# A change to a kernel

A Trainium2 kernel in raw Bass. Each change is traced through the code before it is run; then its result is given, and at the end why.

## The inputs

The reference program's inputs, by name, type and shape:

~~~text
x: float32 [6250, 256]
src: int32 [200000]
dst: int32 [200000]
edge_weight: float32 [200000]
L0_gnn_weight: float32 [256, 256]
L0_gnn_bias: float32 [256]
L0_mix_Wq: float32 [256, 256]
L0_mix_bq: float32 [256]
L0_mix_Wk: float32 [256, 256]
L0_mix_bk: float32 [256]
L0_mix_Wv: float32 [256, 256]
L0_mix_bv: float32 [256]
L0_mix_Wo: float32 [256, 256]
L0_mix_bo: float32 [256]
L0_mix_W1: float32 [256, 1024]
L0_mix_b1: float32 [1024]
L0_mix_W2: float32 [1024, 256]
L0_mix_b2: float32 [256]
L0_mix_ln1_g: float32 [256]
L0_mix_ln1_b: float32 [256]
L0_mix_ln2_g: float32 [256]
L0_mix_ln2_b: float32 [256]
L0_ffn_gamma: float32 [256]
L0_ffn_beta: float32 [256]
L0_ffn_Wr: float32 [256, 8]
L0_ffn_br: float32 [8]
L0_ffn_W1: float32 [8, 256, 512]
L0_ffn_b1: float32 [8, 512]
L0_ffn_W2: float32 [8, 512, 256]
L0_ffn_b2: float32 [8, 256]
~~~

## The kernel

This version passes the check below. Parts that the changes do not touch are left out, as marked.

~~~python
import concourse.bass as bass
from concourse import mybir
from contextlib import ExitStack
F32 = mybir.dt.float32
BF16 = mybir.dt.bfloat16
F16 = mybir.dt.float16
F32R = mybir.dt.float32r
I32 = mybir.dt.int32
I16 = mybir.dt.int16
U32 = mybir.dt.uint32
ALU = mybir.AluOpType
ACT = mybir.ActivationFunctionType
# ... lines 13 to 27 left out
NB = -(-N // P)
LASTN = N - (NB - 1) * P
GB = 4
FULL = NB // GB
assert NB == FULL * GB + 1
# ... lines 33 to 42 left out
assert NM <= P
XB = 3
NX = -(-NB // XB)
assert NX <= NQ and NB % XB == 1 and XB <= 3
# ... lines 47 to 50 left out
assert NQ % 2 == 0 and HIS * LOS >= NB and NOWHERE // P >= HIS * LOS
BANKED = 512 // (LOS * CH)
COUNT_BANKS = (4, 5, 7)
assert len(COUNT_BANKS) * BANKED >= NQ and BANKED % 2 == 0
RUN = 16
KP = 120
NF = 4
RECW = NF
MARK = 0x20002000
MARK_HALF = MARK >> 16
LOW_BITS = 0x1FFF9FFF
assert (JT * P + NB * (RUN - 1)) // RUN <= KP
DUP = JT - 1
HIGHS = 129 * RUN
assert HIGHS + KP * RUN < 4096
ROOM = STREAMS * (RUN - 1)
SPLIT = 4
assert BATCH % SPLIT == 0
HALF = 8
UNITS = HALF // 2
NW = -(-(NE + NB * ROOM) // (2 * P)) * 2
STEPS_G = -(-(NW + NB - 1) // HALF)
NG = STEPS_G * HALF
NW = max(NW, NG - NB)
NW += NW % 2
WPAIRS = NW // 2
RINGW = 32
RPAIRS = RINGW // 2
FREED_LAG = 12
HOTS = 3
AHEAD_HOT = HOTS - 1
AHEAD_LOW = AHEAD_HOT + 1
WIN = 8
NWIN = -(-STEPS_G // WIN)
NPART = 4
WT = WIN * HALF
FIRST = 2 * HALF
PARTS = 4
PART = WT // PARTS
assert FIRST == PART
NSLOT = NG * P
LOADS = -(-NG // P)
NGP = LOADS * P
RAW_G = 4
assert NGP // NPART <= 512 and WPAIRS <= 2 * 394  and NB <= P
assert NGP % NPART == 0
ZERO_DMAS = 14
assert NSLOT * RECW % (P * ZERO_DMAS) == 0
ZW0 = NSLOT * RECW // (P * ZERO_DMAS)
DUMP = 2048
ZEROS = 512
UNDER = 26
assert KP * RUN <= DUMP
KV_LAST = (NB - 1) * 5 // 6
BEGIN = KV_LAST + 2
# ... lines 106 to 113 stand in the diff
    return [b for b in range(NB) if kv_step(b) == s]
def local(g, s):
    return s - (BEGIN + g * EVERY)
TOPK = 2
PT = 2 * P
CAP = NB * P + PT
TILES = (TOPK * NB * P + E * (P - 1)) // P
NPAIR = TILES // 2 - E // 2
NSINGLE = max(E, TILES - 2 * NPAIR)
TURNS = NPAIR + NSINGLE
ZW = D + E + 4
TOK = D + E
RING = 5
AHEAD = RING - 1
STEP = 4
LEAD = 4
STEPS = FULL + 2 - LEAD
LAST = STEPS * STEP
ZB = 3
assert TOPK * GB * P == STEP * PT
assert TOPK * GB * P * (STEPS + LEAD - 2) - E * (PT - 1) > PT * (LAST - 1)
assert LAST < NPAIR <= P
LISTED = max(STEP, NPAIR - LAST, NSINGLE)
def width(i):
    return 2 if i < NPAIR else 1
def adds_before(i):
    return 16 * sum(width(n) for n in range(i))
def wait(eng, sem, value, passed=None):
    eng.wait_ge(sem, value)
def wait_apart(eng, sem, value, passed):
    eng.wait_ge(sem, value)
    eng.sem_inc(passed, 1)
class Chain:
    def __init__(self, eng, sem, passed=None):
        self.eng, self.sem, self.k, self.passed = eng, sem, 0, passed
    def __call__(self, ins, apart=False):
        self.k += 1
        ins.then_inc(self.sem, 1)
        (wait_apart if apart else wait)(self.eng, self.sem, self.k, self.passed)
    def later(self, ins):
        self.k += 1
        ins.then_inc(self.sem, 1)
        return self.k
    def settle(self, k):
        wait(self.eng, self.sem, k)
BLANKS = NB + 1
DIGIT = 2048
HALVES = 64
assert BLANKS <= HALVES
def program(nc, x, src, dst, edge_weight, gnn_w, gnn_b, Wq, bq, Wk, bk, Wv, bv, Wo, bo,
            W1, b1, W2, b2, ln1_g, ln1_b, ln2_g, ln2_b, gamma, beta, Wr, br, eW1, eb1, eW2, eb2, out):
# ... lines 165 to 169 left out
    with ctx:
# ... lines 171 to 270 left out
        dest_i = alloc(early, "dest_i", [P, NG], I32)
# ... lines 272 to 276 left out
        hot = [alloc(early, f"hot{h}", [P, HALF, P]) for h in range(HOTS)]
        is_low = [alloc(early, f"is_low{h}", [P, P, HALF], BF16) for h in range(2)]
        iota_x = alloc(early, "iota_x", [P, P, HALF], BF16)
# ... lines 280 to 310 left out
        lrs = alloc(late, "lrs", [P, 2, GB])
# ... lines 312 to 419 left out
        carried = sem("carried")
# ... lines 421 to 446 left out
        var_t = sem("var_t")
        std_t = sem("std_t")
# ... lines 449 to 500 left out
        def converted(s):
            return 1 if s * HALF < FIRST else s // WIN + 2
        def blocks(g):
            return GB if g < FULL else 1
        def stores_before(g, k):
            return 16 * len(range(k, g + 1, 3))
        def sends_before(g, k):
            return sum(16 * TOPK * blocks(n) for n in range(k, g + 1, ZB))
# ... lines 509 to 514 left out
        def _(sp):
# ... lines 516 to 569 left out
            def load_part(w, part):
                lo, hi = part * PART, min((part + 1) * PART, NG - w * WT)
# ... lines 572 to 576 left out
            def load_groups(c):
                n = min(P, NG - c * P)
# ... lines 579 to 592 left out
            def load_rows(to, a, g, done):
                row = g * (GB * P)
                sp.dma_start(to[:, 0:blocks(g), :], a[row:row + blocks(g) * P, :].rearrange("(t p) d -> p t d", p=P)).then_inc(done, 16)
# ... lines 596 to 600 left out
            for k in range(WPAIRS):
# ... lines 602 to 604 left out
                if 0 <= n < WPAIRS - RPAIRS:
                    if n % HALF == 0:
                        _, upto = nc.values_load_multi_w_load_instructions(
                            dest_i[32:33, n:n + HALF], [mybir.EngineType.SP], min_val=1, max_val=NG,
                            skip_runtime_bounds_check_because="two windows more than before, and a sum over NB rows of flags that are 0 or 1")
                    sp.wait_ge(summed, upto[n % HALF] & (2 * P * HALF - 1))
# ... lines 611 to 629 left out
            sp.wait_ge(carried, NG)
# ... lines 631 to 662 left out
        def _(pool):
# ... lines 664 to 721 left out
            pool.iota(iota_x[:, :, :], [[1, P], [0, HALF]], base=0, channel_multiplier=0,
# ... lines 723 to 743 left out
            def send(g, first, last):
                pool.wait_ge(place_done, g + 1)
                for n in range(first, min(last, TOPK * blocks(g))):
# ... lines 747 to 788 left out
        def _(pe):
# ... lines 790 to 912 left out
            def merge(c, to):
                n, m = min(P, NG - c * P), min(P, NW - c * P)
# ... lines 915 to 917 left out
                if more:
                    n = min(P, NG - (c + 1) * P)
# ... lines 920 to 936 left out
            def sum_half(s):
                o = s % HOTS
                _, slot = nc.values_load_multi_w_load_instructions(
                    dest_i[96:97, s * HALF:(s + 1) * HALF], [mybir.EngineType.PE], min_val=0, max_val=RINGW - 1,
                    skip_runtime_bounds_check_because="five bits of a window's number")
                _, upto = nc.values_load_multi_w_load_instructions(
                    dest_i[64:65, s * HALF:(s + 1) * HALF], [mybir.EngineType.PE], min_val=1, max_val=NW,
                    skip_runtime_bounds_check_because="a unit's number less the blocks ahead of it, of which each has a unit")
                pe.wait_ge(hot_done, s + 1)
                for q in range(UNITS):
                    pe.wait_ge(landed, upto[q * 2 + 1] & (2 * P * HALF - 1))
                    if s:
                        pe.wait_ge(carried, (s - 1) * HALF + (q + 1) * 2)
# ... lines 950 to 954 left out
            def turn_keys(g):
# ... lines 956 to 959 left out
                transposes(blocks(g), xn, (4, 5), ktr_done)
# ... lines 961 to 1024 left out
            def turned(g, nb):
                pe.wait_ge(z_done, g + 1)
                for c in range(KC):
                    for j in range(nb):
                        last = pe.transpose(ps[4 + c][:, j * P:(j + 1) * P], zx[g % ZB][:, j, c * P:(c + 1) * P], ident[:, :])
                last.then_inc(zt_done, 1)
# ... lines 1031 to 1036 left out
                last.then_inc(logit_done, 1)
            def ranked(g, nb):
                pe.wait_ge(mask_done, g + 1)
                row = either[:, 0:nb, :].rearrange("p t e -> p (t e)")
                pe.matmul(ps[7][:, 0:nb * E], lhsT=tri_l[:, :], rhs=row, start=True, stop=True)
                pe.matmul(ps[7][:, GB * E:(GB + nb) * E], lhsT=ones[:, :], rhs=row, start=True, stop=True).then_inc(rank_done, 1)
            for s in range(STEPS_G):
                sum_half(s)
                for b in kv_at(s):
                    key_value(b)
                    if b % GB == 1:
                        merge(b // GB + 1, ps[4])
                    if b % GB == GB - 1:
                        turn_keys(b // GB + 1)
                    if b:
                        accumulate(b - 1)
                if s == KV_LAST + 1:
                    accumulate(NB - 1)
                    pe.matmul(ps[7][:, 0:2 * (P + 4)], lhsT=ones[:, :], rhs=nought[:, 0:2 * (P + 4)],
                              start=False, stop=True).then_inc(kvacc_done, 1)
                for g in range(FULL + 1):
                    l, nb = local(g, s), blocks(g)
                    if l == 9 or l == 10:
                        hidden(g, nb, range((l - 9) * 4, (l - 8) * 4))
                    if l == 11:
                        for j in range(min(2, nb)):
                            contracted(g, j, nb)
                    if l == 12:
                        for j in range(2, nb):
                            contracted(g, j, nb)
                    if l == -1:
                        pe.wait_ge(xn2_done, g + 1)
                        if g:
                            pe.wait_ge(relu_done, g * FC)
                        else:
                            pe.wait_ge(ktrc_done, FULL + 1)
                        transposes(nb, xn, (4, 5), tr2_done)
                    if l == 0:
                        query(g, nb)
                    if l == 2:
                        attention(g, nb, g)
                    if l == 5:
                        projected(g, nb)
                    if l == 8:
                        pe.wait_ge(h1_done, g + 1)
                        transposes(nb, h1, (6, 7), trh_done)
                if s == HEAD + 1:
                    pe.wait_ge(late_in, 16 * LATE_DMAS)
                    turned(0, GB)
                    routes(0, GB)
            pe.wait_ge(const_l, 1)
# ... lines 1088 to 1095 stand in the diff
            routes(3, GB)
            ranked(3, GB)
            def tz(i):
                pe.wait_ge(zt_in[i % RING], 16 * (i // RING + 1))
                pe.wait_ge(ztt_done, i)
                for c in range(KC):
                    for t in range(width(i)):
                        last = pe.transpose(ps[0][:, c * PT + t * P:c * PT + (t + 1) * P], zt[i % RING][:, t, c * P:(c + 1) * P], ident[:, :])
                last.then_inc(tz_done, 1)
            def up(i):
                q = i % 2
                if i % STEP == 0 and i <= LAST:
                    pe.wait_ge(map_done, i // STEP + 1)
                e = pe.value_load(expert_i[0:1, i:i + 1], min_val=0, max_val=E - 1)
                pe.wait_ge(w1_done, i + 1)
                pe.wait_ge(ztt_done, i + 1)
                for half in range(2):
                    if i:
                        pe.wait_ge(gelu_done, (i - 1) * 2 + half + 1)
                    for f in range(2 * half, 2 * half + 2):
                        for c in range(KC):
                            last = pe.matmul(ps[1 + half][:, f % 2 * PT:f % 2 * PT + width(i) * P],
                                             lhsT=w1_sel[q][:, c * H + f * P:c * H + (f + 1) * P],
                                             rhs=zt_t[q][:, c, 0:width(i) * P], start=(c == 0), stop=(c == KC - 1))
                    last.then_inc(up_done, 1)
                return e
            def down(i, e):
                q = i % 2
                pe.wait_ge(gelu_done, i * 2 + 2)
                pe.wait_ge(y_done, i)
                for t in range(width(i)):
                    for f in range(HC):
                        last = pe.matmul(ps[3][:, t * D:(t + 1) * D], lhsT=h_t[q][:, f, t * P:(t + 1) * P],
                                         rhs=w_all[:, ds(e, 1), 1, f * D:(f + 1) * D].rearrange("p e n -> p (e n)"),
                                         start=(f == 0), stop=(f == HC - 1))
                last.then_inc(down_done, 1)
            pe.wait_ge(weights_in, 32 * E)
            tz(0)
            for i in range(TURNS + 1):
                k, j, n = i // STEP, i % STEP, i // STEP + LEAD
                if i < TURNS:
                    e = up(i)
                if i + 1 < TURNS:
                    tz(i + 1)
                if j == 2 and n <= FULL:
                    routes(n, blocks(n))
                if i:
                    down(i - 1, before_e)
                if j == 1 and n <= FULL:
                    turned(n, blocks(n))
                if j == 3 and n <= FULL:
                    ranked(n, blocks(n))
                before_e = e
        @block.scalar
        def _(act):
# ... lines 1151 to 1203 left out
            def deviate(n):
# ... lines 1205 to 1220 left out
                act.activation(rstd[:, b:b + nb], total[:, 1, 0:nb], ACT.Sqrt, bias=eps_col[:, 0:1], scale=1.0 / D).then_inc(std_done, 1)
# ... lines 1222 to 1251 left out
                if q < NX:
                    copy_turned(q)
                if q + 1 < NX:
                    deviate(q + 1)
                if q:
                    pack(q - 1, 1)
                if q < NX:
                    take(q)
            pack(NQ - 1, 0)
            pack(NQ - 1, 1)
            def weigh_edges(s):
                a, h, o = s // WIN % 2, s % 2, s % HOTS
                act.wait_ge(is_low_done, s + 1)
                act.wait_ge(conv_done, converted(s))
                if s >= HOTS:
                    act.wait_ge(summed, (s - HOTS + 1) * HALF)
                for k in range(HALF):
                    col = s % WIN * HALF + k
                    last = act.activation(hot[o][:, k, :], is_low[h][:, :, k], ACT.Copy, scale=t_w[a][:, col:col + 1])
                last.then_inc(hot_done, 1)
            def keys(b):
                if b >= 2:
                    act.wait_ge(acc_done, b - 1)
                act.wait_ge(kraw_done, b + 1)
                act.activation(vaug[:, b % 2, :, 0:P], ps[6][:, D:2 * D].rearrange("p (c e) -> p c e", c=KC), ACT.Copy).then_inc(v_read, 1)
                act.activation(kneg[:, b % 2, :], kraw[:, b % 2, :], ACT.Exp)
                act.activation(krelu[:, b % 2, :], kraw[:, b % 2, :], ACT.Relu).then_inc(kexp_done, 1)
            def load_x(to, g, nb, done):
                if nb == GB:
                    act.dma_start(to[:, :, :], x[ds(g * (GB * P), GB * P), :].rearrange("(t p) d -> p t d", p=P)).then_inc(done, 16)
                else:
                    act.dma_start(to[0:LASTN, 0, :], x[FULL * GB * P:N, :]).then_inc(done, 16)
            def load_part(w, part):
                lo, hi = part * PART, min((part + 1) * PART, NG - w * WT)
                act.wait_ge(conv_done, w)
                if lo < hi:
                    act.dma_start(raws[w % 2][:, lo:hi, :], table[:, w * WT + lo:w * WT + hi, :]).then_inc(raw_in[w % 2], 16)
            def load_groups(c):
                n = min(P, NG - c * P)
                act.wait_ge(dense_ready, c - RAW_G + 1)
                act.dma_start(raw_g[c % RAW_G][0:n, :, :].rearrange("g r c -> g (r c)"),
                              groups[c * P:c * P + n, :]).then_inc(raw_g_in[c // 2 % 2], 16)
            def load_rows(to, a, g, done):
                row = g * (GB * P)
                act.dma_start(to[:, 0:blocks(g), :], a[row:row + blocks(g) * P, :].rearrange("(t p) d -> p t d", p=P)).then_inc(done, 16)
            def store_resid(g):
                row = g * (GB * P)
                act.wait_ge(mix_done, g + 1)
                act.dma_start(resid[row:row + blocks(g) * P, :].rearrange("(t p) d -> p t d", p=P),
                              fin[:, 0:blocks(g), :]).then_inc(resid_stored, 16)
            def load_expert(e):
# ... lines 1303 to 1308 stand in the diff
                for g in range(3):
                    load_rows(y[g], resid, g, y_in[g])
                for k, a in enumerate((gamma, beta)):
                    act.dma_start(lrow_b[:, k, :], a.partition_broadcast(P)).then_inc(late_in, 16)
                act.dma_start(br_b[:, :], br.partition_broadcast(P)).then_inc(late_in, 16)
                act.dma_start(router_f[:, :, :], Wr.rearrange("(c p) n -> p c n", p=P)).then_inc(late_in, 16)
            def first_experts():
                act.wait_ge(fin_read, FULL + 1)
                for e in EARLY:
                    load_expert(e)
            load_groups(RAW_G)
            load_groups(RAW_G + 1)
            copy_transposed(0, GB, (4, 5), ktr_done, xnT, ktrc_done)
            act.wait_ge(kxn_done, 1)
            load_x(xa, 1, GB, xa_in)
            for s in range(AHEAD_HOT):
                weigh_edges(s)
            for s in range(STEPS_G):
                if s + AHEAD_HOT < STEPS_G:
                    weigh_edges(s + AHEAD_HOT)
                for b in kv_at(s):
                    keys(b)
                    if b % GB == GB - 1:
                        copy_transposed(b // GB + 1, blocks(b // GB + 1), (4, 5), ktr_done, xnT, ktrc_done)
                for g in range(FULL + 1):
                    l, nb = local(g, s), blocks(g)
                    if l == 9 or l == 10:
                        for f in range((l - 9) * 4, (l - 8) * 4):
                            act.wait_ge(ff1_done, g * FC + (f + 1))
                            act.activation(uT[:, f, 0:nb * P], ps[4 + f % 2][:, 0:nb * P], ACT.Relu,
                                           bias=b1_col[:, f:f + 1]).then_inc(relu_done, 1)
                    if l == -1:
                        copy_transposed(g, nb, (4, 5), tr2_done, xnT, trc2_done)
                    if l == 1:
                        for hh in range(KC):
                            act.wait_ge(qneg_done, g * KC + (hh + 1))
                            act.activation(qneg[:, hh, 0:nb * P], qneg[:, hh, 0:nb * P], ACT.Exp).then_inc(qexp_done, 1)
                    if l == 6:
                        act.wait_ge(var1_done, g + 1)
                        act.activation(grs[:, 0:nb], gmv[:, 0:nb, 1], ACT.Sqrt, bias=eps_col[:, 0:1]).then_inc(std1_done, 1)
                    if l == 8:
                        copy_transposed(g, nb, (6, 7), trh_done, hT, trhc_done)
                    if l == 14:
                        act.wait_ge(var2_done, g + 1)
                        act.activation(frs[:, 0:nb], fmv[:, 0:nb, 1], ACT.Sqrt, bias=eps_col[:, 0:1]).then_inc(std2_done, 1)
                for b in kv_at(s):
                    if b % GB == 2 and b // GB + 2 <= FULL:
                        act.wait_ge(kxn_done, b // GB + 2)
                        load_x(xa, b // GB + 2, blocks(b // GB + 2), xa_in)
                    if b % GB == 2 and b // GB + 2 == FULL + 1:
                        act.wait_ge(kxn_done, FULL + 1)
                        load_x(xa, 0, GB, xa_in)
                    if b % GB == 3 and b // GB + 2 + RAW_G < LOADS:
                        load_groups(b // GB + 2 + RAW_G)
                if 2 <= s % WIN < 2 + PARTS and s // WIN + 2 < NWIN:
                    load_part(s // WIN + 2, s % WIN - 2)
                for g in range(FULL + 1):
                    l = local(g, s)
                    if l == 0 and g == 0:
                        act.wait_ge(dense_done, LOADS)
                        load_x(xf, 0, GB, xf_in)
                    if l == -1:
                        act.wait_ge(xn2_done, g + 1)
                        if g < FULL:
                            load_x(xa, g + 1, blocks(g + 1), xa_in)
# ... lines 1374 to 1382 stand in the diff
                act.wait_ge(zt_done, g + 1)
# ... lines 1384 to 1405 stand in the diff
            def z_turned(i):
                q = i % 2
                act.wait_ge(tz_done, i + 1)
                if i >= 2:
                    act.wait_ge(up_done, (i - 1) * 2)
                act.activation(zt_t[q][:, :, 0:width(i) * P], ps[0][:, :].rearrange("p (c n) -> p c n", c=KC)[:, :, 0:width(i) * P],
                               ACT.Copy).then_inc(ztt_done, 1)
            def gelu(i):
                q = i % 2
                act.wait_ge(picked, i + 1)
                if i >= 2:
                    act.wait_ge(down_done, i - 1)
                for half in range(2):
                    act.wait_ge(up_done, i * 2 + half + 1)
                    for f in range(2 * half, 2 * half + 2):
                        last = act.activation(h_t[q][:, f, 0:width(i) * P], ps[1 + half][:, f % 2 * PT:f % 2 * PT + width(i) * P], ACT.Gelu,
                                              bias=b1_sel[q][:, f:f + 1])
                    last.then_inc(gelu_done, 1)
            def take_up(i):
                q = i % 2
                if i % STEP == 0 and i <= LAST:
                    act.wait_ge(map_done, i // STEP + 1)
                e = act.value_load(expert_i[0:1, i:i + 1], min_val=0, max_val=E - 1)
                if i >= 2:
                    act.wait_ge(up_done, (i - 1) * 2)
                act.activation(w1_sel[q][:, :], w_all[:, ds(e, 1), 0, :].rearrange("p e n -> p (e n)"), ACT.Copy).then_inc(w1_done, 1)
            act.wait_ge(weights_in, 32 * E)
            odds(3)
            take_up(0)
            z_turned(0)
            for i in range(TURNS):
                k, j, n = i // STEP, i % STEP, i // STEP + LEAD
                if i + 1 < TURNS:
                    take_up(i + 1)
                gelu(i)
                if i + 1 < TURNS:
                    z_turned(i + 1)
                if i == 0:
                    deviation(LEAD)
                if j == 1 and n <= FULL:
                    turned(n)
                if j == 3 and n <= FULL:
                    odds(n)
                if j == 2 and n < FULL:
                    deviation(n + 1)
        @block.vector
        def _(dve):
            seq = Chain(dve, dve_seq, dve_passed)
            srci, dsti, shifted = [e[:, :].bitcast(I32) for e in (eb, ea, ed)]
            dve.memset(srci[:, EDGE_COLS:ECP], NOWHERE)
# ... lines 1456 to 1635 left out
            def parts_in(w):
                return 16 * sum(1 for v in range(w % 2, w + 1, 2) for part in range(PARTS)
                                if part * PART < NG - v * WT and (v or part * PART >= FIRST))
            def convert(w, lo=0, hi=WT):
                a, n = w % 2, min(hi, NG - w * WT)
# ... lines 1641 to 1658 left out
            def select(s):
# ... lines 1660 to 1662 left out
                col = s % WIN * HALF
                dve.tensor_tensor(out=is_low[h][:, :, :], in0=iota_x[:, :, :],
                                  in1=t_low[a][:, None, col:col + HALF].to_broadcast([P, P, HALF]), op=ALU.is_equal).then_inc(is_low_done, 1)
            def carry_on(s):
                _, where = nc.values_load_multi_w_load_instructions(
                    dest_i[0:1, s * HALF:(s + 1) * HALF], [mybir.EngineType.DVE], min_val=0, max_val=NB,
                    skip_runtime_bounds_check_because="a sum over NB rows of flags that are 0 or 1")
                for q in range(UNITS):
                    for t in range(2):
                        g = s * HALF + q * 2 + t
                        there = R[:, ds(where[q * 2 + t], 1), :].rearrange("p a d -> p (a d)")
                        if g:
                            dve.wait_ge(carried, g)
                        if t == 0:
                            dve.wait_ge(summed, s * HALF + (q + 1) * 2)
                        dve.tensor_tensor(out=there, in0=there, in1=ps[q][:, t * D:(t + 1) * D], op=ALU.add).then_inc(carried, 1)
            def widen_keys(g):
# ... lines 1680 to 1682 left out
                for j in range(blocks(g)):
# ... lines 1684 to 1696 left out
            def widen(n, nb, s):
# ... lines 1698 to 1706 left out
                dve.wait_ge(carried, (s + 1) * HALF)
# ... lines 1708 to 1759 left out
            def choose_rows(c):
                k, n = c % 2, min(P, NG - c * P)
# ... lines 1762 to 1798 left out
            for k in range(NPART):
                lo, hi = k * (NGP // NPART), min((k + 1) * (NGP // NPART), NG)
# ... lines 1801 to 1814 left out
            def read(g):
                k, nb = g % 3, blocks(g)
                dve.wait_ge(y_in[k], 16 * (g // 3 + 1))
                dve.scalar_tensor_tensor(out=y[k][:, 0:nb, :], in0=R[:, g * GB:g * GB + nb, :], scalar=0.0, in1=y[k][:, 0:nb, :],
                                         op0=ALU.max, op1=ALU.add).then_inc(v_done, 1)
            def spread_of(g):
                k, nb = g % 3, blocks(g)
                wait_apart(dve, v_done, g + 1, dve_passed)
                for j in range(nb):
                    last = dve.bn_stats(out=lstats[:, j, :], in_=y[k][:, j, :])
                seq(last, apart=True)
                for j in range(nb):
                    last = dve.bn_aggr(out=lmv[:, g % 2, j, :], in_=lstats[:, j, :])
                seq(last)
                dve.tensor_scalar(out=lrs[:, g % 2, 0:nb], in0=lmv[:, g % 2, 0:nb, 1], scalar1=1.0 + EPS, scalar2=EPS * EPS,
                                  op0=ALU.mult, op1=ALU.add).then_inc(var_t, 1)
            def norm(g):
                nb = blocks(g)
                k, z = g % 2, zx[g % ZB]
                dve.wait_ge(std_t, g + 1)
                seq(dve.reciprocal(out=lrs[:, k, 0:nb], in_=lrs[:, k, 0:nb]))
                if g >= ZB:
                    dve.wait_ge(z_sent[g % ZB], sends_before(g - ZB, g % ZB))
                for j in range(nb):
                    last = dve.scalar_tensor_tensor(out=z[:, j, 0:D], in0=y[g % 3][:, j, :], scalar=lmv[:, k, j, 0:1],
                                                    in1=lrow_b[:, 0, :], op0=ALU.subtract, op1=ALU.mult)
                seq(last)
                for j in range(nb):
                    last = dve.scalar_tensor_tensor(out=z[:, j, 0:D], in0=z[:, j, 0:D], scalar=lrs[:, k, j:j + 1],
                                                    in1=lrow_b[:, 1, :], op0=ALU.mult, op1=ALU.add)
                last.then_inc(z_done, 1)
            def prefer(n):
                nb = blocks(n)
                dve.wait_ge(logit_done, n + 1)
                seq(dve.tensor_tensor(out=logit[:, 0:nb, :], in0=ps[6][:, 0:nb * E].rearrange("p (t e) -> p t e", e=E),
                                      in1=br_b[:, None, :].to_broadcast([P, nb, E]), op=ALU.add), apart=True)
                for j in range(nb):
                    last = dve.max(out=top[:, j, :], in_=logit[:, j, :])
                seq(last, apart=True)
                for j in range(nb):
                    last = dve.max_index(out=topi[:, j, :], in_max=top[:, j, :], in_values=logit[:, j, :])
                seq(last)
                dve.tensor_tensor(out=gw[:, 0:nb, 0], in0=top[:, 0:nb, 1], in1=top[:, 0:nb, 0], op=ALU.subtract).then_inc(gap_done, 1)
            def mark(n):
                nb = blocks(n)
                seq(dve.tensor_copy(out=topf[:, 0:nb, :], in_=topi[:, 0:nb, 0:TOPK]))
                for m in range(TOPK):
                    last = dve.tensor_tensor(out=chosen[:, m, 0:nb, :], in0=iota_row[:, None, 0:E].to_broadcast([P, nb, E]),
                                             in1=topf[:, 0:nb, m:m + 1].to_broadcast([P, nb, E]), op=ALU.is_equal)
                seq(last)
                dve.tensor_tensor(out=either[:, 0:nb, :], in0=chosen[:, 0, 0:nb, :], in1=chosen[:, 1, 0:nb, :],
                                  op=ALU.add).then_inc(mask_done, 1)
            for s in range(STEPS_G):
                if s + AHEAD_LOW < STEPS_G:
                    select(s + AHEAD_LOW)
                if local(FULL, s) == 16:
                    finish(FULL, 1)
                if s == HEAD + 1:
# ... lines 1873 to 1880 stand in the diff
                for b in kv_at(s):
                    keys(b)
                    if b % GB == 0 and b // GB < FULL:
                        widen_keys(b // GB + 1)
                    if b % GB == 1 and b // GB + 2 < LOADS:
                        choose_rows(b // GB + 2)
                    if b % GB == 2:
                        place_dense(b // GB + 1, ps[4])
                    phi(b)
                if s == KV_LAST + 1:
                    close_keys()
                for g in range(FULL + 1):
                    l, nb = local(g, s), blocks(g)
                    if l == 13:
                        dve.wait_ge(ff2_done, g + 1)
                        if g:
                            dve.wait_ge(resid_stored, g * 16)
                        add_halves(nb, fin, h1, 6).then_inc(fin_read, 1)
                    if l == 14:
                        dve.wait_ge(fin_read, g + 1)
                        moments(fin, nb, fmv, var2_done)
                    if l == 17 and g < FULL:
                        finish(g, nb)
                    if l == -2:
                        widen(g, nb, s)
                    if l == 1:
                        queries(g, nb)
                    if l in (3, 4):
                        weigh_heads(g, nb, l - 3)
                    if l == 5:
                        seq(dve.tensor_tensor(out=xn[:, 0:nb, :], in0=xn[:, 0:nb, :], in1=wide(0, nb), op=ALU.add))
                    if l == 6:
                        dve.wait_ge(wo_done, g + 1)
                        seq(add_halves(nb, tmp, xn, 4))
                        moments(tmp, nb, gmv, var1_done)
                    if l == 7:
                        layer_norm(g, nb, tmp, gmv, grs, std1_done, (2, 3), h1).then_inc(h1_done, 1)
                    if l == 9:
                        dve.wait_ge(trh_done, g + 1)
                        dve.tensor_tensor(out=h1[:, 0:nb, :], in0=h1[:, 0:nb, :], in1=wide(1, nb), op=ALU.add)
                if HEAD <= s <= HEAD + 1:
                    dve.wait_ge(carried, (s + 1) * HALF)
                    read(s - HEAD)
                    spread_of(s - HEAD)
            def weigh_shares(n):
                z, nb = zx[n % ZB], blocks(n)
                dve.wait_ge(exp_done, n + 1)
                seq(dve.tensor_scalar(out=gw[:, 0:nb, 2], in0=gw[:, 0:nb, 1], scalar1=1.0, scalar2=None, op0=ALU.add))
                seq(dve.reciprocal(out=gw[:, 0:nb, 2], in_=gw[:, 0:nb, 2]))
                seq(dve.tensor_tensor(out=gw[:, 0:nb, 3], in0=gw[:, 0:nb, 1], in1=gw[:, 0:nb, 2], op=ALU.mult))
                for m in range(TOPK):
# ... lines 1932 to 1936 left out
            def settle(n):
                nb = blocks(n)
# ... lines 1939 to 1945 left out
                    last = dve.tensor_tensor(out=pick[:, m, 0:nb, :], in0=chosen[:, m, 0:nb, :], in1=rowpos[:, 0:nb, :], op=ALU.mult)
                seq(last)
                seq(dve.tensor_reduce(out=posf[:, :, 0:nb], in_=pick[:, :, 0:nb, :], axis=mybir.AxisListType.X, op=ALU.add))
                dve.tensor_copy(out=pos_r[n % ZB][:, :, 0:nb], in_=posf[:, :, 0:nb]).then_inc(place_done, 1)
            def list_pairs(first, last):
                n = last - first
                seq(dve.tensor_tensor(out=filled_i[:, :], in0=run[:, 0, :], in1=first_row[:, :], op=ALU.subtract))
                if last == NPAIR:
                    seq(dve.tensor_scalar(out=tiles_i[:, :], in0=filled_i[:, :], scalar1=float(P - 1), scalar2=None, op0=ALU.add))
                    seq(dve.tensor_scalar(out=tiles_i[:, :], in0=tiles_i[:, :], scalar1=P.bit_length() - 1, scalar2=None,
                                          op0=ALU.logical_shift_right))
                    seq(dve.tensor_scalar(out=filled_i[:, :], in0=tiles_i[:, :], scalar1=1, scalar2=None, op0=ALU.logical_shift_right))
                else:
                    seq(dve.tensor_scalar(out=filled_i[:, :], in0=filled_i[:, :], scalar1=PT.bit_length() - 1, scalar2=None,
                                          op0=ALU.logical_shift_right))
                seq(dve.tensor_tensor_scan(out=ends[:, :], data0=ones[:, 0:E], data1=filled_i[:, :], initial=0.0, op0=ALU.mult, op1=ALU.add))
                seq(dve.tensor_tensor(out=ends[:, :], in0=ends[:, :], in1=taken[:, :], op=ALU.subtract))
                dve.scalar_tensor_tensor(out=taken[:, :], in0=ends[:, :], scalar=float(n), in1=taken[:, :], op0=ALU.min, op1=ALU.add)
                if last < NPAIR:
                    name_tiles(first, n, filled_i, 2).then_inc(map_done, 1)
                else:
                    seq(name_tiles(first, n, filled_i, 2))
                    seq(dve.tensor_tensor_scan(out=ends[:, :], data0=ones[:, 0:E], data1=tiles_i[:, :], initial=0.0,
                                               op0=ALU.mult, op1=ALU.add))
                    seq(dve.scalar_tensor_tensor(out=ends[:, :], in0=taken[:, :], scalar=-2.0, in1=ends[:, :], op0=ALU.mult, op1=ALU.add))
                    name_tiles(NPAIR, NSINGLE, tiles_i, 1).then_inc(map_done, 1)
            def name_tiles(first, n, have, tiles):
                rows_each = tiles * P
                seq(dve.tensor_tensor(out=start[:, :], in0=have[:, :], in1=ends[:, :], op=ALU.subtract))
                seq(dve.scalar_tensor_tensor(out=start[:, :], in0=start[:, :], scalar=float(rows_each), in1=first_row[:, :],
                                             op0=ALU.mult, op1=ALU.add))
                dve.tensor_tensor(out=leap[:, 0:E - 1], in0=start[:, 1:E], in1=start[:, 0:E - 1], op=ALU.subtract)
                seq(dve.tensor_tensor(out=past[:, 0:n, :], in0=iota_row[:, 0:n, None].to_broadcast([P, n, E]),
                                      in1=ends[:, None, :].to_broadcast([P, n, E]), op=ALU.is_ge))
                seq(dve.tensor_reduce(out=count_e[:, 0:n], in_=past[:, 0:n, :], axis=AX, op=ALU.add))
                seq(dve.tensor_tensor(out=past[:, 0:n, :], in0=past[:, 0:n, :], in1=leap[:, None, :].to_broadcast([P, n, E]), op=ALU.mult))
                seq(dve.tensor_reduce(out=hops[:, 0:n], in_=past[:, 0:n, :], axis=AX, op=ALU.add))
                seq(dve.scalar_tensor_tensor(out=hops[:, 0:n], in0=hops[:, 0:n], scalar=start[:, 0:1], in1=step_row[:, tiles - 1, 0:n],
                                             op0=ALU.add, op1=ALU.add))
                dve.tensor_scalar(out=row_i[:, first:first + n], in0=hops[:, 0:n], scalar1=float(E * CAP), scalar2=None, op0=ALU.min)
                return dve.tensor_scalar(out=expert_i[:, first:first + n], in0=count_e[:, 0:n], scalar1=float(E - 1), scalar2=None,
                                         op0=ALU.min)
            def mark_tails():
                seq(dve.tensor_scalar(out=tail_f[:, :], in0=run[:, 0, :], scalar1=part_col[:, 0:1], scalar2=None, op0=ALU.add))
                dve.tensor_copy(out=tail_i[:, :], in_=tail_f[:, :]).then_inc(tail_done, 1)
            dve.wait_ge(const_l, 1)
            for t in range(2):
                dve.tensor_scalar(out=step_row[:, t, :], in0=iota_row[:, 0:LISTED], scalar1=float((t + 1) * P), scalar2=None, op0=ALU.mult)
            dve.memset(taken[:, :], 0.0)
            dve.memset(leap[:, E - 1:E], float(E * CAP))
# ... lines 1996 to 2009 stand in the diff
            spread_of(3)
            prefer(2)
            mark(2)
            weigh_shares(2)
            settle(2)
            list_pairs(0, STEP)
            norm(3)
            prefer(3)
            mark(3)
            def choose(i):
                q = i % 2
                if i % STEP == 0 and i <= LAST:
                    dve.wait_ge(map_done, i // STEP + 1)
                e = dve.value_load(expert_i[0:1, i:i + 1], min_val=0, max_val=E - 1)
                if i >= 2:
                    dve.wait_ge(gelu_done, i * 2 - 2)
                dve.tensor_copy(out=b1_sel[q][:, :], in_=b1_cols[:, ds(e, 1), :].rearrange("p e f -> p (e f)")).then_inc(picked, 1)
                return e
            def weigh(i, e):
                q = i % 2
                dve.wait_ge(down_done, i + 1)
                if i >= 2:
                    dve.wait_ge(y_added, adds_before(i - 1))
                seq(dve.tensor_tensor(out=y_w[q][:, 0:width(i), :], in0=ps[3][:, 0:width(i) * D].rearrange("p (t d) -> p t d", d=D),
                                      in1=b2_b[:, ds(e, 1), :].to_broadcast([P, width(i), D]), op=ALU.add))
                for t in range(width(i)):
                    last = dve.tensor_scalar(out=y_w[q][:, t, :], in0=y_w[q][:, t, :], scalar1=zt[i % RING][:, t, D:D + E][:, ds(e, 1)],
                                             scalar2=None, op0=ALU.mult)
                last.then_inc(y_done, 1)
            dve.wait_ge(cols_in, 16 * (E + 1))
            e = choose(0)
            following = choose(1)
            weigh_shares(3)
            settle(3)
            list_pairs(STEP, 2 * STEP)
            read(LEAD)
            spread_of(LEAD)
            for i in range(TURNS):
                k, j, n = i // STEP, i % STEP, i // STEP + LEAD
                if i:
                    following = choose(i + 1) if i + 1 < TURNS else None
                if j == 0 and n <= FULL:
                    norm(n)
                if j == 1 and n < FULL:
                    read(n + 1)
                    spread_of(n + 1)
                if j == 2 and n <= FULL:
                    prefer(n)
                    mark(n)
                if j == 3 and n <= FULL:
# ... lines 2060 to 2085 left out
~~~

## The check

Each version is built for the chip and then run in the instruction-level simulator with its race detector on. The run must end, and the outputs must be finite and agree with the reference within bounds. A version can fail by a data race, a semaphore race, a deadlock, NaN or inf, wrong values, a read of memory that it has not written, or a refusal by the build. The simulator fills memory that was never written with NaN and refuses most reads of bytes that still belong to an earlier tile.

## Change 1, to the kernel above

~~~diff
--- before.py
+++ after.py
@@ -106,8 +106,8 @@
 EVERY = 12
 LOADED = BEGIN + FULL * EVERY + 12
 assert BEGIN + FULL * EVERY + 16 < STEPS_G
-HEAD = LOADED + 2
-assert HEAD + 3 == STEPS_G and (HEAD + 1) * HALF >= NG - (NB - 2 * GB)
+HEAD = LOADED + 1
+assert HEAD + 4 == STEPS_G and (HEAD + 1) * HALF >= NG - (NB - 3 * GB)
 def kv_step(b):
     return b * 5 // 6
 def kv_at(s):
@@ -1088,8 +1088,8 @@
             ranked(0, GB)
             turned(1, GB)
             routes(1, GB)
+            turned(2, GB)
             ranked(1, GB)
-            turned(2, GB)
             routes(2, GB)
             ranked(2, GB)
             turned(3, GB)
@@ -1303,6 +1303,10 @@
                 for n, (w, chunks) in enumerate(((eW1, KC), (eW2, HC))):
                     act.dma_start(w_all[:, e, n, :].rearrange("p (c n) -> p c n", c=chunks),
                                   w[e, :, :].rearrange("(c p) n -> p c n", p=P)).then_inc(weights_in, 16)
+            def deviation(g):
+                nb = blocks(g)
+                act.wait_ge(var_t, g + 1)
+                act.activation(lrs[:, g % 2, 0:nb], lrs[:, g % 2, 0:nb], ACT.Sqrt).then_inc(std_t, 1)
             def first_rows():
                 act.wait_ge(ff2_done, FULL + 1)
                 act.wait_ge(resid_stored, 16 * FULL)
@@ -1374,9 +1378,11 @@
                     if l == 18 and g < FULL:
                         store_resid(g)
                         load_x(xf, g + 1, blocks(g + 1), xf_in)
-                if s == HEAD - 2:
+                if s == HEAD - 1:
                     first_rows()
                 if s == HEAD:
+                    deviation(0)
+                if s == HEAD + 1:
                     first_experts()
             def turned(g):
                 T = blocks(g) * P
@@ -1384,22 +1390,17 @@
                 for c in range(KC):
                     last = act.activation(zT[:, c, 0:T], ps[4 + c][:, 0:T], ACT.Copy)
                 last.then_inc(ztc_done, 1)
-            def deviation(g):
-                nb = blocks(g)
-                act.wait_ge(var_t, g + 1)
-                act.activation(lrs[:, g % 2, 0:nb], lrs[:, g % 2, 0:nb], ACT.Sqrt).then_inc(std_t, 1)
             def odds(g):
                 nb = blocks(g)
                 act.wait_ge(gap_done, g + 1)
                 act.activation(gw[:, 0:nb, 1], gw[:, 0:nb, 0], ACT.Exp).then_inc(exp_done, 1)
-            deviation(0)
             turned(0)
             deviation(1)
             odds(0)
+            deviation(2)
             turned(1)
+            turned(2)
             odds(1)
-            deviation(2)
-            turned(2)
             deviation(3)
             odds(2)
             turned(3)
@@ -1873,8 +1874,13 @@
                     dve.wait_ge(late_in, 16 * LATE_DMAS)
                     norm(0)
                 if s == HEAD + 2:
+                    norm(1)
                     prefer(0)
                     mark(0)
+                if s == HEAD + 3:
+                    dve.wait_ge(carried, s * HALF)
+                    read(2)
+                    spread_of(2)
                 carry_on(s)
                 if s % WIN == 1 and s // WIN + 1 < NWIN:
                     convert(s // WIN + 1)
@@ -1996,14 +2002,11 @@
             seq(dve.tensor_copy(out=run[:, 0, :], in_=first_row[:, :]))
             for r in range(ZB):
                 dve.memset(zx[r][:, :, TOK:ZW], 0.0)
-            norm(1)
             weigh_shares(0)
             settle(0)
-            read(2)
-            spread_of(2)
+            norm(2)
             prefer(1)
             mark(1)
-            norm(2)
             weigh_shares(1)
             settle(1)
             read(3)
~~~

### Trace

1. The hunks in order.
- Constants: `HEAD` becomes `LOADED + 1`, with both asserts changed.
- PE tail: `turned(2)` (ps[4], ps[5], `zt_done`) moves before `ranked(1)` (ps[7], `rank_done`).
- ACT: the definition of `deviation` (`lrs`, `var_t`, `std_t`) moves up.
- ACT loop: `first_rows` runs at `HEAD - 1`, `deviation(0)` at `HEAD`, `first_experts` at `HEAD + 1`.
- ACT tail: `deviation(0)` goes. `deviation(2)` precedes `turned(1)`, and `turned(2)` precedes `odds(1)`.
- DVE loop: `norm(1)` (zx[1]) at `HEAD + 2`; `read(2)` and `spread_of(2)` (y[2], lstats, lmv, lrs) at `HEAD + 3`.
- DVE tail: `norm(1)`, `read(2)` and `spread_of(2)` go, and `norm(2)` moves before `prefer(1)`.

2. Do the asserts hold? `NB` is 1 modulo 4 and 1 modulo 3, so it is 13, 25, 37, 49 or 61. Before the change, `STEPS_G` = `LOADED + 5`. `NB` = 49 gives FULL = 12, KV_LAST = 40, BEGIN = 42, LOADED = 42 + 144 + 12 = 198, STEPS_G = 203 and NG = 1624. That satisfies `NSLOT * RECW % (P * ZERO_DMAS) == 0`, since 1624 is divisible by 7. 37 and 61 give NG = 1256 and 1992, and 25 gives 888; none divides by 7. 13 gives LOADED = 12 + 36 + 12 = 60, NG = 520, also not divisible. So NB = 49, HEAD = 199, 199 + 4 = 203, and 200 * 8 = 1600 >= 1624 - 37 = 1587. Both pass.

3. Does `read(g)` take finished rows of `R`? Each block owns a unit, by the printed bound text, so blocks 0 to 11 are finished once 1587 groups are carried. `read(0)` waits `carried` 1600, `read(1)` 1608, and `read(2)` at s = 202 waits `s * HALF` = 1616. The first two waits follow their own step's `carry_on`; the third follows `carry_on(201)`. DVE itself has issued enough increments each time, so none blocks forever.

4. Where do the loop actions land in absolute steps? `first_rows` ran at old `HEAD - 2` = 198 and now runs at 198. `first_experts` ran at 200 and now runs at 200. Neither shifts. What shifts earlier is `read(0)` (200 to 199) and `read(1)` (201 to 200), each with its `spread_of`, `norm(0)` (201 to 200), PE `turned(0)`/`routes(0)` (201 to 200), and `prefer(0)`/`mark(0)` (202 to 201).

5. Can ACT `deviation(0)` at 199 stall the loop? It waits `var_t` 1, from DVE's end of step 199. DVE there needs `summed` from `sum_half(199)`, whose `weigh_edges(199)` ran at ACT step 197. It also needs `y_in[0]`, from `first_rows` at 198. `select(202)` at DVE step 199 needs only an earlier hot step, and `weigh_edges(201)` is issued before the wait. ACT then proceeds to `weigh_edges(202)` at 200, needing `summed` 200 * 8 from `sum_half(199)`. No cycle.

6. Step 200. DVE waits `late_in`, then `norm(0)` waits `std_t` 1, given at 199. After that comes l == 14 of the last group (200 - 186 = 14), whose `var2_done` frees ACT's frs. ACT then runs `first_experts`, waiting `fin_read` 13, given at l == 13 in step 199. The printed late DMAs come from `first_rows`; the value of `LATE_DMAS` is left out.

7. PSUM at step 200. PE `turned(0)` writes ps[4] and ps[5], last read by the relu activations of l 9 and 10, which precede `ff2_done`. `routes(0)` writes ps[6], which DVE's `add_halves(nb, fin, h1, 6)` reads at step 199. Is that read finished? PE waits `z_done` 1, from `norm(0)`, queued on DVE after `add_halves`; the Trainium skill's PSUM page calls VectorE's queue strict FIFO. Between them `spread_of(0)` also waits on the Chain, and `norm(0)` waits on ACT's `std_t`. Closed.

8. Steps 201 and 202. `norm(1)` at 201 waits `std_t` 2 from ACT `deviation(1)`, after the loop and after `turned(0)`. ACT `turned(0)` needs `zt_done` 1, from PE at step 200. `deviation(1)` needs `var_t` 2, from DVE at the end of 200. PE's `routes(0)` needs only that same `turned(0)`. ACT's loop has no wait on DVE steps 201 or 202: the last `weigh_edges` is at 200. So ACT arrives, and `norm(1)` proceeds.

9. `lrs` and `lmv` have two slots. `spread_of(2)` at 202 writes slot 0. Its old readers are `spread_of(0)` itself, `norm(0)` at 200 and ACT `deviation(0)`, which `norm(0)` waited for. `norm(1)` and `prefer(0)` with their Chain waits lie between. `norm(1)` reads slot 1, untouched until `spread_of(3)`. `lstats` from `spread_of(1)` was consumed behind a `seq`. y[2] comes from the unshifted `first_rows`, behind `y_in[2]`.

10. Could zx[1] written at 201 hit memory still live for `finish(FULL)` at 202 (l == 16), or hot tiles? The allocation lines are left out, so this cannot be tested. zx[0] was already written inside the loop before the change, ahead of `finish`. Nothing printed shows a separate home for zx[1]. The memset of zx columns TOK:ZW after the loop is disjoint from 0:D.

11. The tails by hand. DVE: weigh_shares(0), settle(0), norm(2), prefer(1), mark(1), weigh_shares(1), settle(1). ACT: turned(0), deviation(1), odds(0), deviation(2), turned(1), turned(2), odds(1), deviation(3). PE: ranked(0), turned(1), routes(1), turned(2), ranked(1), routes(2).
- `odds(0)` needs `gap_done` 1, from step 201; `deviation(2)` needs `var_t` 3, from 202.
- `settle(0)` takes `ranked(0)`, and `norm(2)` takes `std_t` 3.
- `turned(1)` and `routes(1)` need `z_done` 2 and ACT `turned(1)`, so `logit_done` 2 follows.
- PE `turned(2)` has `z_done` 3 from `norm(2)`, which comes before `prefer(1)`. `mark(1)` releases `ranked(1)`.
- `odds(1)` meets `gap_done` 2, and `deviation(3)` meets `var_t` 4 after `settle(1)`.
Every wait is met.

12. Does PE's moved `turned(2)` overwrite ps[4] and ps[5] before ACT copies group 1? `routes(1)` stands ahead of it and consumes zT of group 1, so it must follow `ztc_done` 2; its wait line is left out, but its place ahead of `turned(2)` is unchanged. zT itself: ACT `turned(2)` waits `zt_done` 3, raised after `routes(1)` in PE's program order, in which matmuls complete. ps[6]: `routes(2)` still follows `ranked(1)`, whose `mask_done` 2 comes after `prefer(1)`. ps[7]: `ranked(1)` needs `mark(1)`, queued after `settle(0)`. All hold.

13. Weighing: no printed line gives a race, cycle or stale value. The riskiest new access is the early `norm(1)` write of zx[1], whose aliasing is not shown. Next is `routes(0)` on ps[6] one step after `add_halves`, closed by `pe.wait_ge(z_done, g + 1)` behind DVE order. The forecast is that the version passes.

Verdict before the run: it passes the check (chance of passing: 81 in 100).

### Result

The version passed the check.

## Why change 1 passed

A near version deadlocked:

~~~text
DeadlockException: Deadlock detected!
simulate(): machine quiescent with 50 timeline(s) still parked — deadlock:
  core 0 I-13835: parked on SemWait { wait: SyncWait { sync_type: semaphore, id: 197, ant_name: Some("place_done"), wait_mode: sem_ge_imm, wait_value: Some(1), wait_reg: None }, receive_overhead_ns: 8 }
  core 0 I-41928: parked on SemWait { wait: SyncWait { sync_type: semaphore, id: 189, ant_name: Some("z_done"), wait_mode: sem_ge_imm, wait_value: Some(1), wait_reg: None }, receive_overhead_ns: 29 }
[cut]
~~~

From that version to this one:

~~~diff
--- before.py
+++ after.py
@@ -1304,4 +1304,8 @@
                     act.dma_start(w_all[:, e, n, :].rearrange("p (c n) -> p c n", c=chunks),
                                   w[e, :, :].rearrange("(c p) n -> p c n", p=P)).then_inc(weights_in, 16)
+            def deviation(g):
+                nb = blocks(g)
+                act.wait_ge(var_t, g + 1)
+                act.activation(lrs[:, g % 2, 0:nb], lrs[:, g % 2, 0:nb], ACT.Sqrt).then_inc(std_t, 1)
             def first_rows():
                 act.wait_ge(ff2_done, FULL + 1)
@@ -1377,4 +1381,6 @@
                 if s == HEAD - 1:
                     first_rows()
+                if s == HEAD:
+                    deviation(0)
                 if s == HEAD + 1:
                     first_experts()
@@ -1385,13 +1391,8 @@
                     last = act.activation(zT[:, c, 0:T], ps[4 + c][:, 0:T], ACT.Copy)
                 last.then_inc(ztc_done, 1)
-            def deviation(g):
-                nb = blocks(g)
-                act.wait_ge(var_t, g + 1)
-                act.activation(lrs[:, g % 2, 0:nb], lrs[:, g % 2, 0:nb], ACT.Sqrt).then_inc(std_t, 1)
             def odds(g):
                 nb = blocks(g)
                 act.wait_ge(gap_done, g + 1)
                 act.activation(gw[:, 0:nb, 1], gw[:, 0:nb, 0], ACT.Exp).then_inc(exp_done, 1)
-            deviation(0)
             turned(0)
             deviation(1)
~~~

The change moves `norm(0)` one step earlier, to the step where the last group reaches `l == 14`. `HEAD + 1` is `LOADED + 2`, and `LOADED` is `BEGIN + FULL * EVERY + 12`, so `local(FULL, HEAD + 1)` is 14 for any block count.

In that step DVE runs `norm(0)` first, which waits `dve.wait_ge(std_t, g + 1)`. Only later does it run `moments(fin, nb, fmv, var2_done)`. ACT in the same step waits `act.wait_ge(var2_done, g + 1)`.

The passing version puts `deviation(0)` under `if s == HEAD:`, one step before that wait, so `std_t` reaches 1 in time.

The near version left `deviation(0)` after the ACT loop. There ACT waits for the last `var2_done`, DVE waits for `std_t` before issuing it, and the `std_t` increment is queued behind ACT's own wait: a cycle.

The message fits. The parked `z_done` wait for 1 is likely PE's `turned(0, GB)`, and the `place_done` wait for 1 is `send` on Pool; both lie downstream of `norm(0)`. The `std_t` and `var2_done` waits themselves are not in the printed part of the message.

Before the change `norm(0)` stood at `l == 15`, after `var2_done`, so the post-loop `deviation(0)` was safe. The rule comes from the code: each engine meets its waits in program order.

The trace in hindsight. The forecast was right. Step 6 decided it: it sets `norm(0)` before l == 14 in step 200 and finds `std_t` 1 "given at 199". Step 5 shows that ACT can reach and leave that earlier wait. 

Step 13 ranks the zx[1] write and ps[6] as riskiest, and leaves out the cycle through `std_t` and `var2_done` that the near version met.

Step 5 on `select(202)`, step 6 on the value of `LATE_DMAS`, step 10 on zx[1]'s home, step 12 on the wait in `routes(1)` and step 3 on which blocks are finished rest partly on left-out lines. The pass settles these for the simulated run only; step 10 and step 12 are not settled for the chip.

To carry over. When work on one engine is moved to an earlier loop step, find where the other engine issues the semaphore it waits for, and check that no wait ahead of that increment needs something the first engine issues only after the moved work.
